# A change to a kernel

A Trainium2 kernel in Tile for eight cores. Each change is traced through the code before it is run; then its result is given, and at the end why.

## The inputs

From the reference program:

~~~python
kernel_name = 'mk_seq_postln_d1_jaxref_r8_20e676'
_drawn_inputs = setup_float32
def setup_float32(seed: int=0):
    np.random.seed(seed)
    _w = jnp.asarray
    def _L0_attn_setup():
        import jax, jax.numpy as jnp
        import numpy as np
        N_HEAD = 32
        ROPE_BASE = 10000.0
        def _rope_cos_sin(T, n_elem, dtype):
            theta = 1.0 / ROPE_BASE ** (jnp.arange(0, n_elem, 2, dtype=dtype) / n_elem)
            seq_idx = jnp.arange(T, dtype=dtype)
            idx_theta = jnp.outer(seq_idx, theta)
            idx_theta2 = jnp.concatenate([idx_theta, idx_theta], axis=-1)
            return (jnp.cos(idx_theta2), jnp.sin(idx_theta2))
        def _apply_rope(x, cos, sin):
            d2 = x.shape[-1] // 2
            rot = jnp.concatenate([-x[..., d2:], x[..., :d2]], axis=-1)
            return x * cos + rot * sin
        key = jax.random.key(0)
        k1, k2, k3, k4 = jax.random.split(key, 4)
        B, T, C = (1, 256, 512)
        s_in = 1.0 / np.sqrt(C)
        return {'x': jax.random.normal(k1, (B, T, C), jnp.float32), 'w_attn': jax.random.normal(k2, (3 * C, C), jnp.float32) * s_in, 'w_proj': jax.random.normal(k3, (C, C), jnp.float32) * s_in, 'adapter_wte': jax.random.normal(k4, (10, C), jnp.float32), 'gating': jnp.ones((1,), jnp.float32)}
    _L0_attn_in = _L0_attn_setup()
    def _L0_ffn_setup():
        import jax, jax.numpy as jnp
        import numpy as np
        TOP_K = 2
        SCALING = 32.0 / 64.0
        key = jax.random.key(0)
        ks = jax.random.split(key, 6)
        Bsz, S, Din, Dout, R, E = (4, 256, 512, 512, 64, 16)
        x = jax.random.normal(ks[0], (Bsz, S, Din), dtype=jnp.float32)
        base_w = jax.random.normal(ks[1], (Dout, Din), dtype=jnp.float32) * 0.02
        base_b = jax.random.normal(ks[2], (Dout,), dtype=jnp.float32) * 0.02
        A = jax.random.normal(ks[3], (R, Din), dtype=jnp.float32) * (1.0 / np.sqrt(Din))
        B = jax.random.normal(ks[4], (E, Dout, R), dtype=jnp.float32) * 0.02
        router_w = jax.random.normal(ks[5], (E, Din), dtype=jnp.float32) * 0.02
        return {'x': x, 'base_w': base_w, 'base_b': base_b, 'A': A, 'B': B, 'router_w': router_w}
    _L0_ffn_in = _L0_ffn_setup()
    _d = {'L0_attn_x': _L0_attn_in['x'], 'L0_attn_w_attn': _L0_attn_in['w_attn'], 'L0_attn_w_proj': _L0_attn_in['w_proj'], 'L0_attn_adapter_wte': _L0_attn_in['adapter_wte'], 'L0_attn_gating': _L0_attn_in['gating'], 'L0_ffn_base_w': _L0_ffn_in['base_w'], 'L0_ffn_base_b': _L0_ffn_in['base_b'], 'L0_ffn_A': _L0_ffn_in['A'], 'L0_ffn_B': _L0_ffn_in['B'], 'L0_ffn_router_w': _L0_ffn_in['router_w']}
    _x0 = _d['L0_attn_x']
    _d['L0_attn_x'] = jax.random.normal(jax.random.fold_in(jax.random.key(0), 1), (2, 1024, 512), dtype=_x0.dtype)
    del _x0
    return _d
def setup_float32(seed=0):
    import zlib
    import numpy as np
    out = dict(_drawn_inputs(seed))
    spreads = {}
    factors = {'L0_ffn_base_b': 3.179}
    for name, (base, spread) in spreads.items():
        noise = np.random.default_rng([zlib.crc32(name.encode()), seed]).standard_normal(out[name].shape)
        drawn = base * np.exp(spread * noise) if base else spread * noise
        out[name] = jnp.asarray(drawn.astype(out[name].dtype))
    for name, factor in factors.items():
        out[name] = (out[name] * factor).astype(out[name].dtype)
    return out
def setup_inputs():
    return {k: jnp.asarray(v).astype(jnp.bfloat16) for k, v in setup_float32(0).items()}
~~~

## The kernel

This version passes the check below.

~~~python
import numpy as np
import ml_dtypes
import concourse.bass as bass
from concourse import mybir
from concourse.libnrt import (
    PhysicalAddress,
    get_dma_mask_from_physical,
    logical_to_physical_core_id,
)
BF = mybir.dt.bfloat16
F32 = mybir.dt.float32
I32 = mybir.dt.int32
U32 = mybir.dt.uint32
AF = mybir.ActivationFunctionType
ALU = mybir.AluOpType
AX = mybir.AxisListType
ET = mybir.EngineType
GROUPS = [list(range(8))]
BLOCKS = [(0, 512), (512, 512)]
CHUNKS = [(0, 512, 0), (512, 512, 1)]
LIMIT = 280.0 * 280.0
NEG = -1.0e30
WARM = 8
KEEP = 3
def input_shard_spec():
    return {"L0_attn_x": ("core_a", None, None)}
def _np_bf(a):
    return np.ascontiguousarray(a).astype(ml_dtypes.bfloat16)
def _constants():
    eye = np.eye(128, dtype=np.float32)
    rot = np.zeros((128, 256), np.float32)
    for h in range(8):
        for d in range(16):
            rot[16 * h + d, 32 * h + d] = 1.0
            if d < 8:
                rot[16 * h + d + 8, 32 * h + 16 + d] = -1.0
            else:
                rot[16 * h + d - 8, 32 * h + 16 + d] = 1.0
    dupsum = np.zeros((128, 128), np.float32)
    sumonly = np.zeros((128, 128), np.float32)
    duptop = np.zeros((128, 128), np.float32)
    for j in range(4):
        for d in range(16):
            for s in (0, 16):
                for t in (0, 16):
                    dupsum[32 * j + d + s, 32 * j + d + t] = 1.0
                sumonly[32 * j + d + s, 32 * j + d] = 1.0
                duptop[32 * j + d, 32 * j + d + s] = 1.0
    ones32 = np.zeros((128, 32), np.float32)
    for j in range(4):
        ones32[32 * j : 32 * j + 32, 8 * j : 8 * j + 8] = 1.0
    kk, qq = np.meshgrid(np.arange(128), np.arange(128), indexing="ij")
    mneg = np.where(kk > qq, NEG, 0.0)
    early = np.concatenate([eye, rot, dupsum, ones32, 0.5 * ones32], axis=1)
    selv = np.zeros((2, 128, 128), np.float32)
    for g in range(2):
        for j in range(4):
            for d in range(16):
                selv[g, 32 * j + d, 16 * (4 * g + j) + d] = 1.0
    lsel = np.zeros((2, 128, 8), np.float32)
    for g in range(2):
        for j in range(4):
            lsel[g, 32 * j + 16, 4 * g + j] = 1.0
    amask = np.zeros((128, 4), np.float32)
    for j in range(4):
        amask[32 * j : 32 * j + 32, j] = 1.0
    vmask = np.zeros((128, 128), np.float32)
    for h in range(8):
        vmask[10 * h : 10 * h + 10, 16 * h : 16 * h + 16] = 1.0
    late = np.concatenate(
        [selv[0], selv[1], lsel[0], lsel[1], amask, vmask, duptop, sumonly, mneg], axis=1
    )
    theta = 1.0 / 10000.0 ** (np.arange(0, 16, 2) / 16.0)
    ang = np.outer(np.arange(1024), theta)
    ang = np.concatenate([ang, ang], axis=1)
    tab = np.concatenate([np.cos(ang).T, np.sin(ang).T], axis=0)
    tab = np.concatenate([tab] * 4, axis=0)
    f = np.zeros((128, 21), np.float32)
    f[:, 0] = 1e-5
    f[:, 1] = ((np.arange(128) % 32) < 16).astype(np.float32)
    f[:, 2] = ((np.arange(128) % 32) == 16).astype(np.float32)
    f[:, 3] = ((np.arange(128) % 32) == 17).astype(np.float32)
    f[:, 4:20] = np.arange(16)[None, :]
    f[:, 20] = f[:, 3] * NEG
    return _np_bf(early), _np_bf(late), _np_bf(tab), f
def kernel(tc, ins, outs):
    nc = tc.nc
    with tc.sbuf_pool(name="sb", bufs=1) as pool, tc.sbuf_pool(name="rot", bufs=2) as rot, tc.psum_pool(
        name="ps", bufs=1
    ) as pp:
        with tc.manual_schedule(engines={ET.PE, ET.Activation, ET.DVE, ET.Pool, ET.SP}):
            _body(tc, nc, ins, outs, pool, rot, pp)
class Lane:
    def __init__(self, *gens):
        self.q = list(gens)
        self.kind = None
    def add(self, *gens):
        self.q.extend(gens)
    def _next(self):
        while self.q:
            try:
                self.kind = next(self.q[0])
                return
            except StopIteration:
                self.q.pop(0)
                self.kind = None
    def early(self):
        if self.kind == "A":
            self._next()
    def step(self):
        if self.kind != "A":
            self._next()
    def drain(self):
        while self.q:
            self._next()
def _body(tc, nc, ins, outs, pool, rot, pp):
    PE, ACT, DVE, PO, SP = nc.tensor, nc.scalar, nc.vector, nc.gpsimd, nc.sync
    c_early, c_late, c_tab, c_f = _constants()
    NE, NL = c_early.shape[1], c_late.shape[1]
    d_early = nc.inline_tensor(c_early, name="c_early")
    d_late = nc.inline_tensor(c_late, name="c_late")
    d_tab = nc.inline_tensor(c_tab, name="c_tab")
    d_f = nc.inline_tensor(c_f, name="c_f")
    d_mbig = nc.inline_tensor(
        _np_bf(np.where(np.arange(896)[None, :] - 384 > np.arange(128)[:, None], NEG, 0.0)), name="c_mbig"
    )
    x = ins["L0_attn_x"]
    w = ins["L0_attn_w_attn"]
    NC = len(CHUNKS)
    cst = pool.tile([128, NE], BF, name="cst")
    cl = pool.tile([128, NL], BF, name="cl")
    tab = pool.tile([128, 1024], BF, name="tab")
    mbig = pool.tile([128, 896], BF, name="mbig")
    cf = pool.tile([128, 21], F32, name="cf")
    xt = pool.tile([128, 8, 512], BF, name="xt")
    wn = pool.tile([128, 3, 512], BF, name="wn")
    wte = pool.tile([10, 512], BF, name="wte")
    gat = pool.tile([128, 1], BF, name="gat")
    xres = pool.tile([128, NC, 512], BF, name="xres")
    w2n = pool.tile([128, 4, 128], BF, name="w2n")
    bn = pool.tile([128, 4, 2, 64], BF, name="bn")
    arn = pool.tile([128, 512], BF, name="arn")
    rtn = pool.tile([16, 512], BF, name="rtn")
    biasb = pool.tile([128, 512], BF, name="biasb")
    SP.dma_start(out=cst[:], in_=d_early[:, :])
    for i in range(2):
        (ACT if i == 0 else SP).dma_start(out=xt[:, 2 * i : 2 * i + 2, :],
                                          in_=x[0, 256 * i : 256 * i + 256, :].rearrange("(t p) c -> p t c", p=128))
    pid_s = nc.partition_id(engines=[ET.SP, ET.Activation, ET.DVE])
    hg = pid_s % 4
    ACT.dma_start(
        out=wn[:],
        in_=w.rearrange("(s o) c -> o s c", s=3)[bass.ds(hg * 128, 128), :, :],
    )
    ACT.dma_start(out=tab[:], in_=d_tab[:, :])
    ACT.dma_start(out=cf[:], in_=d_f[:, :])
    SP.dma_start(out=wte[:], in_=ins["L0_attn_adapter_wte"][:, :])
    SP.dma_start(out=cl[:], in_=d_late[:, :])
    SP.dma_start(out=xt[:, 4:8, :], in_=x[0, 512:1024, :].rearrange("(t p) c -> p t c", p=128))
    SP.dma_start(out=gat[:], in_=ins["L0_attn_gating"][:].partition_broadcast(128))
    col = bass.ds(hg * 128, 128)
    with tc.If(pid_s < 4) as cmp:
        SP.dma_start(out=w2n[:], in_=ins["L0_attn_w_proj"].rearrange("(t p) c -> p t c", p=128)[:, :, col])
    with cmp.Else():
        SP.dma_start(out=w2n[:], in_=ins["L0_ffn_base_w"].rearrange("(t p) c -> p t c", p=128)[:, :, col])
    for e in range(2):
        SP.dma_start(
            out=bn[:, :, e, :],
            in_=ins["L0_ffn_B"][bass.ds(pid_s * 2 + e, 1), :, :].rearrange("e (t p) r -> p (e t) r", p=128),
        )
    SP.dma_start(out=arn[0:64, :], in_=ins["L0_ffn_A"][:, :])
    SP.dma_start(out=arn[64:128, :], in_=ins["L0_ffn_A"][:, :])
    SP.dma_start(out=rtn[:], in_=ins["L0_ffn_router_w"][:, :])
    for ci, (c0, cn, _) in enumerate(CHUNKS):
        T = cn // 4
        SP.dma_start(out=xres[:T, ci, :], in_=x[0, bass.ds(hg * T + c0, T), :])
    ident = cst[:, 0:128]
    o = 128
    rotm = cst[:, o : o + 256]; o += 256
    dupsum = cst[:, o : o + 128]; o += 128
    ones_q = cst[:, o : o + 32]; o += 32
    ones_k = cst[:, o : o + 32]; o += 32
    selv = [cl[:, 0:128], cl[:, 128:256]]
    lsel = [cl[:, 256:264], cl[:, 264:272]]
    o = 272
    amask = cl[:, o : o + 4]; o += 4
    vmask = cl[:, o : o + 128]; o += 128
    duptop = cl[:, o : o + 128]; o += 128
    sumonly = cl[:, o : o + 128]; o += 128
    mneg = cl[:, o : o + 128]; o += 128
    eps = cf[:, 0:1]
    mcol = cf[:, 1:2]
    ocol = cf[:, 2:3]
    hcol = cf[:, 3:4]
    hbig = cf[:, 20:21]
    iota16 = cf[:, 4:20]
    warm = pool.tile([128, 1], F32, name="warm")
    wz = pool.tile([128, 512], BF, name="wz")
    DVE.memset(warm[:], 1.0)
    DVE.memset(wz[:], 0.0)
    ACT.preload_act_table_set("natural_log_exp_and_others")
    xT = pool.tile([128, 4, 1024], BF, name="xT")
    wqT = pool.tile([128, 4, 256], BF, name="wqT")
    wkT = pool.tile([128, 4, 256], BF, name="wkT")
    wvT = pool.tile([128, 4, 128], BF, name="wvT")
    qa = [pool.tile([128, 1024], BF, name=f"qa{g}") for g in range(2)]
    ka = [pool.tile([128, 1024], BF, name=f"ka{g}") for g in range(2)]
    kd = [pool.tile([128, 1024], BF, name=f"kd{g}") for g in range(2)]
    odiag = [pool.tile([128, 1024], BF, name=f"odiag{g}") for g in range(2)]
    for g in range(2):
        PO.memset(odiag[g][:], 0.0)
    vaug = pool.tile([128, 8, 8, 32], BF, name="vaug")
    PO.memset(vaug[:, :, :, 16:32], 1.0)
    nmax = pool.tile([128, 1], F32, name="nmax")
    PO.memset(nmax[:], 0.0)
    acol = [pool.tile([128, 1], F32, name=f"acol{b}") for b in range(2)]
    for b in range(2):
        PO.memset(acol[b][:], 1.0)
    SP.dma_start(out=mbig[:], in_=d_mbig[:, :])
    SP.dma_start(out=biasb[:], in_=ins["L0_ffn_base_b"][:].partition_broadcast(128))
    wteT = pool.tile([128, 4, 8, 10], BF, name="wteT")
    akb = [[pool.tile([128, 4, 10], BF, name=f"akb{b}{g}") for g in range(2)] for b in range(2)]
    avb = pool.tile([80, 128], BF, name="avb")
    oa = pool.tile([128, 1024], BF, name="oa")
    wsh = pool.tile([128, 1024], BF, name="wsh")
    wall = pool.tile([128, 8, 1024], BF, name="wall")
    AT = pool.tile([128, 4, 128], BF, name="AT")
    RT = pool.tile([128, 4, 16], BF, name="RT")
    gbuf = [pool.tile([128, 8, 512], BF, name=f"gbuf{c}") for c in range(NC)]
    ysend = [pool.tile([128, 8, cn // 4], BF, name=f"ysend{c}") for c, (_, cn, _) in enumerate(CHUNKS)]
    yrecv = [pool.tile([128, 8, cn // 4], BF, name=f"yrecv{c}") for c, (_, cn, _) in enumerate(CHUNKS)]
    for gb in gbuf:
        PO.memset(gb[:], 0.0)
    wpT = lambda i: wall[:, i, 0:512]
    bwT = lambda i: wall[:, 4 + i, 0:512]
    BT = lambda p: wall[:, p, 512:1024]
    slots = {"a": 0, "b": 1, "f": 2, "n": 0}
    def at(bank, cols, dtype, name):
        n = cols if dtype == F32 else 2 * cols
        return pp.tile([128, n], dtype, name=f"{name}{bank}{'' if dtype == F32 else 'h'}", offset=bank * 2048)
    def mt(dtype=F32):
        return at(7, 512, dtype, "m")
    def ot(dtype=F32):
        return at(6, 512, dtype, "o")
    def st(dtype=F32):
        slots["n"] = (slots["n"] + 1) % 3
        return at(2 * slots["n"], 1024, dtype, "s")
    def f0(dtype=F32):
        return at(2 * slots["f"], 512, dtype, "f")
    def f1(dtype=F32):
        return at(2 * slots["f"] + 1, 512, dtype, "f")
    def warmup(n):
        t = mt()
        for _ in range(n):
            PE.matmul(t[:], lhsT=wz[:, 0:128], rhs=wz[:], start=True, stop=True)
    def prep_w():
        for s, dst in ((1, wkT), (0, wqT)):
            t = st()
            for kt in range(4):
                PE.matmul(t[:, kt * 256 : kt * 256 + 256], lhsT=wn[:, s, kt * 128 : kt * 128 + 128],
                          rhs=rotm, start=True, stop=True)
            DVE.tensor_copy(dst[:, 0:2, :].rearrange("p a b -> p (a b)"), t[:, 0:512])
            ACT.copy(dst[:, 2:4, :].rearrange("p a b -> p (a b)"), t[:, 512:1024])
    def prep_wv(al):
        t = al(BF)
        for kt in range(4):
            PE.transpose(t[:, kt * 128 : kt * 128 + 128], wn[:, 2, kt * 128 : kt * 128 + 128], ident)
        DVE.tensor_copy(wvT[:].rearrange("p a b -> p (a b)"), t[:, 0:512])
    def xtrans(bi, al, act):
        c0, cn = BLOCKS[bi]
        t0 = c0 // 128
        for half in range(2):
            t = al(BF)
            tt = t[:, 0:1024].rearrange("p (k i c) -> p k i c", k=4, i=2)
            for i in range(2):
                for kt in range(4):
                    PE.transpose(tt[:, kt, i, :], xt[:, t0 + 2 * half + i, kt * 128 : kt * 128 + 128], ident)
            dst = xT[:, :, c0 + 256 * half : c0 + 256 * half + 256]
            src = tt.rearrange("p k i c -> p k (i c)")
            if act == 2:
                ACT.copy(dst, src)
            elif act:
                ACT.copy(dst[:, 2:4], src[:, 2:4])
                DVE.tensor_copy(dst[:, 0:2], src[:, 0:2])
            else:
                DVE.tensor_copy(dst, src)
            yield
    flags = {}
    def proj_qk(bi, al, al2, first):
        c0, cn = BLOCKS[bi]
        sq = [rot.tile([128, 512], BF, name=f"sq{i}") for i in range(4)]
        kc = [rot.tile([128, 512], BF, name=f"kc{g}") for g in range(2)]
        def raw(wT, dst, off, g, s):
            t = al()
            for kt in range(4):
                PE.matmul(t[:, 0:cn], lhsT=wT[:, kt, g * 128 : g * 128 + 128],
                          rhs=xT[:, kt, c0 : c0 + cn], start=kt == 0, stop=kt == 3)
            if first:
                ACT.activation(s[:, 0:cn], t[:, 0:cn], AF.Square)
            DVE.tensor_tensor(out=dst[:, off : off + cn], in0=t[:, 0:cn], in1=tab[:, c0 : c0 + cn], op=ALU.mult)
            if not first:
                DVE.tensor_tensor(out=s[:, 0:cn], in0=dst[:, off : off + cn], in1=dst[:, off : off + cn], op=ALU.mult)
        def fold(g):
            t = al2()
            PE.matmul(t[:, 0:cn], lhsT=dupsum, rhs=kc[g][:, 0:cn], start=True, stop=True)
            if first:
                ACT.copy(ka[g][:, c0 : c0 + cn], t[:, 0:cn])
                DVE.tensor_copy(kd[g][:, c0 : c0 + cn], t[:, 0:cn])
            else:
                DVE.tensor_copy(ka[g][:, c0 : c0 + cn], t[:, 0:cn])
                PO.tensor_copy(kd[g][:, c0 : c0 + cn], ka[g][:, c0 : c0 + cn])
        raw(wkT, kc[0], 0, 0, sq[2])
        yield
        raw(wkT, kc[1], 0, 1, sq[3])
        fold(0)
        yield
        raw(wqT, qa[0], c0, 0, sq[0])
        fold(1)
        yield
        raw(wqT, qa[1], c0, 1, sq[1])
        yield
        o = ones_k if first else ones_q
        return sq, o, o
    def vproj(bi, al, act=False):
        c0, cn = BLOCKS[bi]
        t0, nt = c0 // 128, cn // 128
        t = al()
        for i in range(nt):
            for kt in range(4):
                PE.matmul(t[:, i * 128 : i * 128 + 128], lhsT=xT[:, kt, c0 + i * 128 : c0 + i * 128 + 128],
                          rhs=wvT[:, kt, :], start=kt == 0, stop=kt == 3)
        (ACT.copy if act else DVE.tensor_copy)(vaug[:, t0 : t0 + nt, :, 0:16], t[:, 0:cn].rearrange("p (t h d) -> p t h d", t=nt, h=8))
        yield
    def bound(bi, al, sqs):
        sq, oq, ok = sqs
        c0, cn = BLOCKS[bi]
        DVE.memset(nmax[0:64, :], 0.0)
        t = al()
        for i in range(4):
            PE.matmul(t[32 * i : 32 * i + 32, 0:cn], lhsT=oq if i < 2 else ok, rhs=sq[i][:, 0:cn], start=True, stop=True)
        mx = rot.tile([128, 1], F32, name="mx")
        DVE.tensor_reduce(out=mx[:], in_=t[:, 0:cn], axis=AX.X, op=ALU.max)
        nb = rot.tile([128, 1], BF, name="nb")
        DVE.tensor_tensor(out=nb[:], in0=nmax[:], in1=mx[:], op=ALU.max)
        DVE.tensor_copy(nmax[:], nb[:])
        yield
        t = al(BF)
        PE.transpose(t[0:1, 0:128], nb[:], ident)
        m2 = rot.tile([1, 2], F32, name="m2")
        DVE.tensor_reduce(out=m2[:], in_=t[0:1, 0:128].rearrange("p (a b) -> p a b", a=2), axis=AX.X, op=ALU.max)
        flag = rot.tile([1, 1], I32, name="flag")
        DVE.tensor_scalar(out=flag[:], in0=m2[:, 0:1], scalar1=m2[:, 1:2], scalar2=LIMIT, op0=ALU.mult, op1=ALU.is_gt)
        if bi:
            DVE.tensor_tensor(out=flag[:], in0=flag[:], in1=flags[bi - 1][:], op=ALU.max)
        flags[bi] = flag
        yield
    def adapter_prep(mt):
        t = mt(BF)
        for kt in range(4):
            PE.transpose(t[:, kt * 10 : kt * 10 + 10], wte[:, kt * 128 : kt * 128 + 128], ident[0:10, 0:10])
        DVE.tensor_copy(wteT[:], t[:, 0:40].rearrange("p (k a) -> p k a", k=4).unsqueeze(2).to_broadcast([128, 4, 8, 10]))
        gatf = pool.tile([128, 1], F32, name="gatf")
        DVE.tensor_copy(gatf[:], gat[:])
        yield
        t = mt()
        for g in range(2):
            for kt in range(4):
                PE.matmul(t[:, g * 10 : g * 10 + 10], lhsT=wkT[:, kt, g * 128 : g * 128 + 128],
                          rhs=wteT[:, kt, 0, :], start=kt == 0, stop=kt == 3)
        akt = pool.tile([128, 20], BF, name="akt")
        DVE.tensor_copy(akt[:], t[:, 0:20])
        yield
        t = mt()
        for kt in range(4):
            PE.matmul(t[0:80, 0:128], lhsT=wteT[:, kt, :, :].rearrange("p a b -> p (a b)"), rhs=wvT[:, kt, :],
                      start=kt == 0, stop=kt == 3)
        DVE.scalar_tensor_tensor(out=avb[:], in0=t[0:80, 0:128], scalar=gatf[0:80, :], in1=vmask[0:80, :],
                                 op0=ALU.mult, op1=ALU.mult)
        yield
        t = mt()
        PE.matmul(t[:, 0:20], lhsT=duptop, rhs=akt[:], start=True, stop=True)
        for b, g in ((0, 0), (0, 1), (1, 0), (1, 1)):
            DVE.scalar_tensor_tensor(out=akb[b][g][:], in0=t[:, g * 10 : g * 10 + 10].unsqueeze(1).to_broadcast([128, 4, 10]),
                                     scalar=acol[b][:], in1=amask.unsqueeze(2).to_broadcast([128, 4, 10]),
                                     op0=ALU.mult, op1=ALU.mult)
        yield
    def adapter_block(bi, mt):
        c0, cn = BLOCKS[bi]
        t0, nt = c0 // 128, cn // 128
        t = mt()
        pa = rot.tile([128, 4, 8, 10], F32, name="pa")
        mx = rot.tile([128, 4, 8], F32, name="amx")
        for i in range(nt):
            for g in range(2):
                PE.matmul(t[:, i * 80 + g * 40 : i * 80 + g * 40 + 40],
                          lhsT=qa[g][:, c0 + i * 128 : c0 + i * 128 + 128],
                          rhs=akb[bi][g][:].rearrange("p a b -> p (a b)"), start=True, stop=True)
        v = t[:, 0 : nt * 80].rearrange("p (t h k) -> p t h k", t=nt, h=8)
        DVE.tensor_reduce(out=mx[:, 0:nt], in_=v, axis=AX.X, op=ALU.max)
        DVE.tensor_tensor(out=pa[:, 0:nt], in0=v, in1=mx[:, 0:nt].unsqueeze(3).to_broadcast([128, nt, 8, 10]), op=ALU.subtract)
        yield "A"
        pe_ = rot.tile([128, 4, 8, 10], BF, name="pe_")
        ACT.activation(pe_[:, 0:nt].rearrange("p t h k -> p (t h k)"), pa[:, 0:nt].rearrange("p t h k -> p (t h k)"),
                       AF.Exp, scale=1.0 / float(np.sqrt(512.0)))
        yield
        sm = rot.tile([128, 4, 8], F32, name="asm")
        DVE.tensor_reduce(out=sm[:, 0:nt], in_=pe_[:, 0:nt], axis=AX.X, op=ALU.add)
        DVE.reciprocal(sm[:, 0:nt], sm[:, 0:nt])
        pn = rot.tile([128, 4, 8, 10], BF, name="pn")
        DVE.tensor_tensor(out=pn[:, 0:nt], in0=pe_[:, 0:nt], in1=sm[:, 0:nt].unsqueeze(3).to_broadcast([128, nt, 8, 10]), op=ALU.mult)
        yield
        t = mt(BF)
        for i in range(nt):
            PE.transpose(t[0:80, i * 128 : i * 128 + 128], pn[:, i].rearrange("p h k -> p (h k)"), ident)
        paT = rot.tile([80, 512], BF, name="paT")
        DVE.tensor_copy(paT[:, 0:cn], t[0:80, 0:cn])
        yield
        t = mt()
        PE.matmul(t[:, 0:cn], lhsT=avb[:], rhs=paT[:, 0:cn], start=True, stop=True)
        DVE.tensor_copy(oa[:, c0 : c0 + cn], t[:, 0:cn])
        oadone.add(bi)
        yield
    def wprep(mt):
        t = mt(BF)
        for ot in range(4):
            PE.transpose(t[:, ot * 128 : ot * 128 + 128], w2n[:, ot, :], ident)
            PE.transpose(t[:, 512 + ot * 128 : 512 + ot * 128 + 128], bn[:, ot].rearrange("p e r -> p (e r)"), ident)
        DVE.tensor_copy(wsh[:], t[:])
        with tc.collective(replica_groups=GROUPS, shared_outs=[wall[:]], sems=1, alternate_barrier_sems=True) as cc:
            (r,) = cc.sems
            inc = cc.remote_dma_broadcast_einops(wall[:], wsh[:], remote_sem=r, repeat="R p f -> S p R f")
            cc.wait_inc(r, inc, acquire=[wall[:]])
        yield
        t = mt(BF)
        for it in range(4):
            PE.transpose(t[:, it * 128 : it * 128 + 128], arn[:, it * 128 : it * 128 + 128], ident)
        for it in range(4):
            PE.transpose(t[:, 512 + it * 16 : 512 + it * 16 + 16], rtn[:, it * 128 : it * 128 + 128], ident[0:16, 0:16])
        DVE.tensor_copy(AT[:].rearrange("p a b -> p (a b)"), t[:, 0:512])
        DVE.tensor_copy(RT[:].rearrange("p a b -> p (a b)"), t[:, 512:576])
        yield
    def guard(bi):
        c0, cn = BLOCKS[bi]
        t0, nt = c0 // 128, cn // 128
        if bi:
            warmup(3)
        rv = nc.values_load(flags[bi][0:1, 0:1], skip_runtime_bounds_check_because="the flag is 0 or 1")
        with tc.If(rv > 0):
            DVE.tensor_copy(acol[bi][:], mcol)
            for g in range(2):
                t = st()
                PE.matmul(t[:, 0:cn], lhsT=sumonly, rhs=qa[g][:, c0 : c0 + cn], start=True, stop=True)
                DVE.tensor_scalar(out=qa[g][:, c0 : c0 + cn], in0=t[:, 0:cn], scalar1=hcol, scalar2=None, op0=ALU.add)
                DVE.tensor_scalar(out=ka[g][:, 0 : c0 + cn], in0=ka[g][:, 0 : c0 + cn], scalar1=mcol, scalar2=ocol,
                                  op0=ALU.mult, op1=ALU.add)
                DVE.tensor_scalar(out=kd[g][:, c0 : c0 + cn], in0=kd[g][:, c0 : c0 + cn], scalar1=0.0, scalar2=hbig,
                                  op0=ALU.mult, op1=ALU.add)
            with tc.For_i(0, nt, 1) as i:
                off = i * 128 + c0
                qi = rot.tile([128, 2, 128], BF, name="g_qi", bufs=1)
                ki = rot.tile([128, 2, 128], BF, name="g_ki", bufs=1)
                qh = rot.tile([128, 2, 4, 128], BF, name="g_qh", bufs=1)
                vi = rot.tile([128, 8, 32], BF, name="g_vi", bufs=1)
                mi = rot.tile([128, 512], BF, name="g_mi", bufs=1)
                mp = rot.tile([128, 2, 4, 32], BF, name="g_mp", bufs=1)
                mq = rot.tile([128, 1], F32, name="g_mq", bufs=1)
                am = amask.unsqueeze(2).to_broadcast([128, 4, 128])
                for g in range(2):
                    DVE.tensor_copy(qi[:, g, :], qa[g][:, bass.ds(off, 128)])
                    DVE.tensor_copy(ki[:, g, :], ka[g][:, bass.ds(off, 128)])
                    DVE.tensor_tensor(out=qh[:, g], in0=qi[:, g, :].unsqueeze(1).to_broadcast([128, 4, 128]), in1=am, op=ALU.mult)
                DVE.tensor_copy(vi[:], vaug[:, bass.ds(i + t0, 1), :, :].rearrange("p a h d -> p (a h) d"))
                DVE.tensor_copy(mi[:], mbig[:, bass.ds(384 - i * 128, 512)])
                DVE.memset(mp[:], 0.0)
                for h in range(8):
                    g, j = h // 4, h % 4
                    t = st()
                    for s in range(0, c0 + cn, 512):
                        own = s == c0
                        PE.matmul(t[:, s : s + 512], lhsT=qh[:, g, j, :], rhs=ka[g][:, s : s + 512], start=True, stop=not own)
                        if own:
                            PE.matmul(t[:, s : s + 512], lhsT=ident, rhs=mi[:], start=False, stop=True)
                    DVE.tensor_reduce(out=mq[:], in_=t[:, 0 : c0 + cn], axis=AX.X, op=ALU.max)
                    DVE.tensor_scalar(out=mp[:, g, j, 16:17], in0=mq[:], scalar1=-1.0, scalar2=None, op0=ALU.mult)
                for g in range(2):
                    t = st()
                    PE.matmul(t[:, 0:128], lhsT=ident, rhs=qi[:, g, :], start=True, stop=False)
                    PE.matmul(t[:, 0:128], lhsT=mp[:, g].rearrange("p a b -> p (a b)"), rhs=ident, start=False, stop=True)
                    DVE.tensor_copy(qi[:, g, :], t[:, 0:128])
                    DVE.tensor_copy(qa[g][:, bass.ds(off, 128)], qi[:, g, :])
                    DVE.tensor_tensor(out=qh[:, g], in0=qi[:, g, :].unsqueeze(1).to_broadcast([128, 4, 128]), in1=am, op=ALU.mult)
                    t = st()
                    PE.matmul(t[:, 0:512], lhsT=ki[:, g, :], rhs=qh[:, g].rearrange("p a b -> p (a b)"), start=True, stop=False)
                    for j in range(4):
                        PE.matmul(t[:, j * 128 : j * 128 + 128], lhsT=ident, rhs=mneg, start=False, stop=j == 3)
                    pd = rot.tile([128, 4, 128], BF, name="g_pd", bufs=1)
                    ACT.activation(pd[:].rearrange("p a b -> p (a b)"), t[:, 0:512], AF.Exp, scale=0.25)
                    t = st()
                    for j in range(4):
                        PE.matmul(t[:, j * 128 : j * 128 + 128], lhsT=vi[:, 4 * g : 4 * g + 4, :].rearrange("p a b -> p (a b)"),
                                  rhs=pd[:, j, :], start=True, stop=True)
                    for j in range(4):
                        DVE.tensor_copy(odiag[g][32 * j : 32 * j + 32, bass.ds(off, 128)],
                                        t[32 * j : 32 * j + 32, j * 128 : j * 128 + 128])
    def units(ci):
        c0, cn, _ = CHUNKS[ci]
        t0, nt = c0 // 128, cn // 128
        segs = [(t0 + i, i * 128, cn - i * 128) for i in range(nt)]
        if t0:
            segs = [(0, 0, cn)] + segs + [(kt, 0, cn) for kt in range(1, t0)]
        out, cur, used = [], [], 0
        for kt, q0, n in segs:
            while n:
                diag = kt >= t0 and q0 == (kt - t0) * 128
                m = min(128 if diag else n, 512 - used)
                cur.append((kt, q0, m, used, diag))
                q0, n, used = q0 + m, n - m, used + m
                if used == 512:
                    out.append((512, cur))
                    cur, used = [], 0
        if cur:
            out.append((used, cur))
        return out
    def idle_mm(n, t):
        for _ in range(n):
            PE.matmul(t[:, 0:512], lhsT=wz[:, 0:128], rhs=wz[:], start=False, stop=False)
    opened = [False]
    osb = {}
    oadone = set()
    obs = [None]
    pend = []
    def s_unit(ci, g, b):
        c0 = CHUNKS[ci][0]
        slots["b"], slots["f"] = slots["f"], slots["b"]
        S = [at(2 * slots["a"], 1024, F32, "s"), at(2 * slots["b"], 1024, F32, "s")]
        nseg = len(b[1])
        for i, (kt, q0, n, col, diag) in enumerate(b[1]):
            lk = kd if diag else ka
            for pr in range(2):
                for hh in range(2):
                    j = 2 * pr + hh
                    PE.matmul(S[pr][:, hh * 512 + col : hh * 512 + col + n],
                              lhsT=lk[g][32 * j : 32 * j + 32, kt * 128 : kt * 128 + 128],
                              rhs=qa[g][32 * j : 32 * j + 32, c0 + q0 : c0 + q0 + n],
                              start=i == 0, stop=i == nseg - 1, tile_position=(32 * j, 0))
        return S
    def exp_unit(S, b):
        P = [rot.tile([128, 2, 512], BF, name=f"P{pr}", bufs=4) for pr in range(2)]
        for pr in range(2):
            ACT.activation(P[pr][:, :, 0 : b[0]], S[pr][:].rearrange("p (a b) -> p a b", a=2)[:, :, 0 : b[0]],
                           AF.Exp, scale=0.25)
            for kt, q0, n, col, diag in b[1]:
                if diag:
                    v = P[pr][:, :, col : col + 128]
                    PO.affine_select(out=v, in_=v, pattern=[[0, 2], [1, 128]], base=0, channel_multiplier=-1,
                                     compare_op=ALU.is_ge, fill=0.0)
        return P
    def pv_unit(ci, g, b, P, first, last):
        cn = CHUNKS[ci][1]
        ns = len(b[1])
        opened[0] = not last
        if first:
            obs[0] = ot()
        obank = obs[0]
        for si, (kt, q0, n, col, diag) in enumerate(b[1]):
            for j in range(4):
                PE.matmul(obank[32 * j : 32 * j + 32, q0 : q0 + n], lhsT=vaug[:, kt, 4 * g + j, :],
                          rhs=P[j // 2][:, j % 2, col : col + n], start=first and si == 0, stop=last and si == ns - 1,
                          tile_position=(0, 32 * j))
        if last:
            ob = rot.tile([128, 512], BF, name=f"ob{g}")
            c0 = CHUNKS[ci][0]
            DVE.tensor_tensor(out=ob[:, 0:cn], in0=obank[:, 0:cn], in1=odiag[g][:, c0 : c0 + cn], op=ALU.add)
            osb[ci, g] = ob
    def attention(ci, lanes, flush=False):
        bl = units(ci)
        for g in range(2):
            for bi, b in enumerate(bl):
                S = s_unit(ci, g, b)
                for ln in lanes:
                    ln.early()
                P = exp_unit(S, b)
                if opened[0]:
                    idle_mm(KEEP if ci else 1, obs[0])
                for ln in lanes:
                    ln.step()
                if len(pend) > 1:
                    pv_unit(*pend.pop(0))
                pend.append((ci, g, b, P, bi == 0, bi == len(bl) - 1))
        if flush:
            while pend:
                pv_unit(*pend.pop(0))
    def normalize(ci, al, al2):
        c0, cn, _ = CHUNKS[ci]
        T = cn // 4
        nt = cn // 128
        tl = al()
        for i in range(nt):
            for g in range(2):
                PE.matmul(tl[:, i * 8 : i * 8 + 8], lhsT=osb[ci, g][:, i * 128 : i * 128 + 128], rhs=lsel[g],
                          start=g == 0, stop=g == 1)
        rl = rot.tile([128, 4, 8], F32, name="rl")
        DVE.reciprocal(rl[:, 0:nt].rearrange("p a b -> p (a b)"), tl[:, 0 : nt * 8])
        rx = rot.tile([128, 4, 8, 16], BF, name="rx")
        DVE.tensor_copy(rx[:, 0:nt], rl[:, 0:nt].unsqueeze(3).to_broadcast([128, nt, 8, 16]))
        tv = al2()
        for g in range(2):
            PE.matmul(tv[:, 0:cn], lhsT=selv[g], rhs=osb[ci, g][:, 0:cn], start=g == 0, stop=g == 1)
        yv = rot.tile([128, 512], BF, name="yv")
        (ACT.copy if ci == NC - 1 else DVE.tensor_copy)(yv[:, 0:cn], tv[:, 0:cn])
        yield
        while CHUNKS[ci][2] not in oadone:
            yield
        tr = al()
        for i in range(nt):
            PE.matmul(tr[:, i * 128 : i * 128 + 128], lhsT=rx[:, i].rearrange("p a b -> p (a b)"), rhs=ident,
                      start=True, stop=True)
        DVE.tensor_tensor(out=yv[:, 0:cn], in0=tr[:, 0:cn], in1=yv[:, 0:cn], op=ALU.mult)
        for half in range(2):
            DVE.tensor_tensor(out=ysend[ci][:, 4 * half : 4 * half + 4, :].rearrange("p a b -> p (a b)"),
                              in0=yv[:, 0:cn], in1=oa[:, c0 : c0 + cn], op=ALU.add)
        with tc.collective(replica_groups=GROUPS, shared_outs=[yrecv[ci][:]], sems=1, alternate_barrier_sems=True) as cc:
            (r,) = cc.sems
            inc = cc.remote_dma_broadcast_einops(yrecv[ci][:], ysend[ci][:].rearrange("p a b -> p (a b)"), remote_sem=r,
                                                 rearrange="R p (S t) -> S p R t")
            cc.wait_inc(r, inc, acquire=[yrecv[ci][:]])
        for _ in range(2 if ci < NC - 1 else 1):
            yield
    def layernorm(t, T, out, pre):
        st_ = rot.tile([128, 1, 6], F32, name=pre + "st")
        DVE.bn_stats(out=st_[:T, 0, :], in_=t)
        mv = rot.tile([128, 2], F32, name=pre + "mv")
        DVE.bn_aggr(out=mv[:T], in_=st_[:T])
        yield "A"
        rs = rot.tile([128, 1], F32, name=pre + "rs")
        ACT.activation(rs[:T], mv[:T, 1:2], AF.Ln, bias=eps[:T])
        ACT.activation(rs[:T], rs[:T], AF.Exp, scale=-0.5)
        yield
        DVE.tensor_scalar(out=out, in0=t, scalar1=mv[:T, 0:1], scalar2=rs[:T], op0=ALU.subtract, op1=ALU.mult)
    def tail(ci, al, sh, sh2):
        c0, cn, _ = CHUNKS[ci]
        T = cn // 4
        ys = rot.tile([128, 4, 128], BF, name="ys")
        bsel = (pid_s // 4) * 4
        DVE.tensor_copy(ys[:, :, 0:T], yrecv[ci][:, bass.ds(bsel, 4), :])
        t = al()
        PE.matmul(t[:T, 0:512], lhsT=ident[0:T, 0:T], rhs=xres[:T, ci, :], start=True, stop=False)
        if ci == NC - 1:
            idle_mm(6, t)
        for i in range(4):
            PE.matmul(t[:T, 0:512], lhsT=ys[:, i, 0:T], rhs=wpT(i), start=False, stop=i == 3)
        if ci == NC - 1:
            warmup(6)
        x1 = rot.tile([128, 512], BF, name="x1")
        yield from layernorm(t[:T, 0:512], T, x1[:T], "a")
        x1b = rot.tile([128, 512], BF, name="x1b")
        PO.tensor_tensor(out=x1b[:T], in0=x1[:T], in1=biasb[:T], op=ALU.add)
        yield
        t = sh(BF)
        for i in range(4):
            PE.transpose(t[:, i * T : i * T + T], x1[:T, i * 128 : i * 128 + 128], ident[0:T, 0:T])
        x1T = rot.tile([128, 4, 128], BF, name="x1T")
        DVE.tensor_copy(x1T[:, :, 0:T], t[:, 0 : 4 * T].rearrange("p (a b) -> p a b", a=4))
        yield
        t = sh()
        if ci == NC - 1:
            warmup(1)
        for i in range(4):
            PE.matmul(t[:T, 0:16], lhsT=x1T[:, i, 0:T], rhs=RT[:, i, :], start=i == 0, stop=i == 3)
        last = ci == NC - 1
        th = sh2() if last else t
        for i in range(4):
            PE.matmul(th[:, 128 : 128 + T], lhsT=AT[:, i, :], rhs=x1T[:, i, 0:T], start=i == 0, stop=i == 3)
        lo = t[:, 0:16]
        if not last:
            lo = rot.tile([128, 16], F32, name="lo")
            DVE.tensor_copy(lo[:T], t[:T, 0:16])
        m8 = rot.tile([128, 8], F32, name="m8")
        DVE.max(out=m8[:T], in_=lo[:T])
        i8 = rot.tile([128, 8], U32, name="i8")
        if last:
            DVE.max_index(out=i8[:T], in_max=m8[:T], in_values=lo[:T])
        nm = rot.tile([128, 1], F32, name="nm")
        DVE.tensor_scalar(out=nm[:T], in0=m8[:T, 0:1], scalar1=-1.0, scalar2=None, op0=ALU.mult)
        if ci < NC - 1:
            h2 = rot.tile([128, 128], BF, name="h2")
            DVE.tensor_copy(h2[:, 0:T], t[:, 128 : 128 + T])
        yield "A"
        ex = rot.tile([128, 16], F32, name="ex")
        zz = rot.tile([128, 1], F32, name="zz")
        ACT.activation(ex[:T], lo[:T], AF.Exp, bias=nm[:T], accum_out=zz[:T])
        if last:
            h2 = rot.tile([128, 128], BF, name="h2")
            ACT.copy(h2[:, 0:T], th[:, 128 : 128 + T])
        if not last:
            DVE.max_index(out=i8[:T], in_max=m8[:T], in_values=lo[:T])
        i2 = rot.tile([128, 2], F32, name="i2")
        DVE.tensor_copy(i2[:T], i8[:T, 0:2])
        mk = rot.tile([128, 16], F32, name="mk")
        DVE.tensor_scalar(out=mk[:T], in0=iota16[:T], scalar1=i2[:T, 0:1], scalar2=None, op0=ALU.is_equal)
        DVE.scalar_tensor_tensor(out=mk[:T], in0=iota16[:T], scalar=i2[:T, 1:2], in1=mk[:T], op0=ALU.is_equal, op1=ALU.add)
        s12 = rot.tile([128, 1], F32, name="s12")
        DVE.scalar_tensor_tensor(out=ex[:T], in0=ex[:T], scalar=1.0, in1=mk[:T], op0=ALU.mult, op1=ALU.mult,
                                 accum_out=s12[:T])
        DVE.tensor_scalar(out=zz[:T], in0=zz[:T], scalar1=1e-6, scalar2=s12[:T], op0=ALU.mult, op1=ALU.add)
        comb = rot.tile([128, 16], BF, name="comb")
        DVE.reciprocal(zz[:T], zz[:T])
        DVE.tensor_scalar(out=comb[:T], in0=ex[:T], scalar1=zz[:T], scalar2=0.5, op0=ALU.mult, op1=ALU.mult)
        mm = [(x1T[:, i, 0:T], bwT(i)) for i in range(4)] + [(ident[0:T, 0:T], x1b[:T, :])]
        if ci == NC - 1:
            tz = al()
            for i, (l, r) in enumerate(mm):
                PE.matmul(tz[:T, 0:512], lhsT=l, rhs=r, start=i == 0, stop=False)
            idle_mm(3, tz)
        yield
        ut = rot.tile([128, 8, 128], BF, name="ut")
        for p0 in range(0, 8, 4):
            t = (sh if p0 == 0 else sh2)()
            for p in range(4):
                for e in range(2):
                    k = 2 * (p0 + p) + e
                    PE.matmul(t[64 * e : 64 * e + 64, p * T : p * T + T], lhsT=comb[:T, k : k + 1].to_broadcast([T, 64]),
                              rhs=ident[0:T, 0:T], start=True, stop=True, tile_position=(0, 64 * e))
            DVE.tensor_tensor(out=ut[:, p0 : p0 + 4, 0:T], in0=t[:, 0 : 4 * T].rearrange("p (a b) -> p a b", a=4),
                              in1=h2[:, 0:T].unsqueeze(1).to_broadcast([128, 4, T]), op=ALU.mult)
        yield
        if ci < NC - 1:
            tz = al()
            for i, (l, r) in enumerate(mm):
                PE.matmul(tz[:T, 0:512], lhsT=l, rhs=r, start=i == 0, stop=False)
                if i == 2:
                    yield
            yield
        t = tz
        if ci == NC - 1:
            idle_mm(2, tz)
        for p in range(8):
            PE.matmul(t[:T, 0:512], lhsT=ut[:, p, 0:T], rhs=BT(p), start=False, stop=p == 7)
            if p == 3 and ci < NC - 1:
                yield
        x2 = rot.tile([128, 512], BF, name="x2")
        yield from layernorm(t[:T, 0:512], T, x2[:T], "b")
        gb = gbuf[ci]
        with tc.collective(replica_groups=GROUPS, shared_outs=[gb[:]], sems=1, alternate_barrier_sems=True) as cc:
            (r,) = cc.sems
            for arm in tc.SwitchCoreId([ET.Pool], n=128):
                rank = arm.logical % 8
                base = arm.logical - rank
                me = int(arm) % 128
                tgt = logical_to_physical_core_id(base, arm.node_id_4)
                pa = PhysicalAddress.from_phys(tgt, node_id=arm.node_id_4)
                cc.remote_dma(gb[:T, rank, :], x2[:T, :], remote_sem=r, pid=pa.pnc, routing_id=pa.rid,
                              dma_engine_mask=get_dma_mask_from_physical(me, tgt))
                if rank == 0:
                    inc = sum(
                        bin(get_dma_mask_from_physical(logical_to_physical_core_id(base + q, arm.node_id_4), tgt)).count("1")
                        for q in range(8)
                    )
                    cc.wait_inc(r, inc, acquire=[gb[:]])
        for b in range(2):
            (SP if b == 0 or ci < NC - 1 else ACT).dma_start(
                out=outs[0][b, c0 : c0 + cn, :].rearrange("(j p) c -> p j c", p=T),
                in_=gb[:T, 4 * b : 4 * b + 4, :],
            )
        yield
    def run(gen):
        while True:
            try:
                next(gen)
            except StopIteration as e:
                return e.value
    def idle(n):
        for _ in range(n):
            yield
    warmup(WARM)
    run(xtrans(0, st, 1))
    prep_w()
    sqs = run(proj_qk(0, st, st, True))
    b0 = bound(0, st, sqs)
    next(b0)
    prep_wv(mt)
    xg = xtrans(1, st, 2)
    next(xg)
    run(b0)
    run(xg)
    run(vproj(0, st, True))
    guard(0)
    def block1():
        sqs = yield from proj_qk(1, f0, f1, False)
        yield from bound(1, f0, sqs)
    def ready(ci):
        while (ci, 1) not in osb:
            yield
        yield
    la = Lane(block1(), vproj(1, f0))
    lb = Lane(wprep(mt), adapter_prep(mt))
    attention(0, [la, lb])
    while la.q:
        la._next()
        lb._next()
    guard(1)
    lb.add(adapter_block(0, mt), adapter_block(1, f1))
    lt = Lane(ready(0), normalize(0, f0, f1), tail(0, mt, f0, f1))
    attention(1, [lt, lb], flush=True)
    lb.drain()
    lb = lt
    nz = normalize(1, st, st)
    next(nz)
    next(nz)
    lb.drain()
    run(nz)
    run(tail(1, ot, st, st))
~~~

## The check

Each version is built for the chip and then run in the instruction-level simulator with its race detector on. The run must end, and the outputs must be finite and agree with the reference within bounds. A version can fail by a data race, a semaphore race, a deadlock, NaN or inf, wrong values, a read of memory that it has not written, or a refusal by the build. The simulator fills memory that was never written with NaN and refuses most reads of bytes that still belong to an earlier tile. Tile gives a tile its slot at its first write; tiles of one tag take their slots in the order in which the code first writes them, while other ready work may be reordered; a deadlock over slots is found when the kernel is built.

## Change 1, to the kernel above

~~~diff
--- before.py
+++ after.py
@@ -21,7 +21,7 @@
 LIMIT = 280.0 * 280.0
 NEG = -1.0e30
 WARM = 8
-KEEP = 3
+KEEP = 2
 def input_shard_spec():
     return {"L0_attn_x": ("core_a", None, None)}
 def _np_bf(a):
@@ -249,10 +249,10 @@
         return at(2 * slots["f"], 512, dtype, "f")
     def f1(dtype=F32):
         return at(2 * slots["f"] + 1, 512, dtype, "f")
-    def warmup(n):
-        t = mt()
+    def warmup(n, al=None):
+        t = (al or mt)()
         for _ in range(n):
-            PE.matmul(t[:], lhsT=wz[:, 0:128], rhs=wz[:], start=True, stop=True)
+            PE.matmul(t[:, 0:512], lhsT=wz[:, 0:128], rhs=wz[:], start=True, stop=True)
     def prep_w():
         for s, dst in ((1, wkT), (0, wqT)):
             t = st()
@@ -384,7 +384,7 @@
                                      scalar=acol[b][:], in1=amask.unsqueeze(2).to_broadcast([128, 4, 10]),
                                      op0=ALU.mult, op1=ALU.mult)
         yield
-    def adapter_block(bi, mt):
+    def adapter_block(bi, mt, evac=False):
         c0, cn = BLOCKS[bi]
         t0, nt = c0 // 128, cn // 128
         t = mt()
@@ -396,6 +396,10 @@
                           lhsT=qa[g][:, c0 + i * 128 : c0 + i * 128 + 128],
                           rhs=akb[bi][g][:].rearrange("p a b -> p (a b)"), start=True, stop=True)
         v = t[:, 0 : nt * 80].rearrange("p (t h k) -> p t h k", t=nt, h=8)
+        if evac:
+            DVE.tensor_copy(pa[:, 0:nt], v)
+            v = pa[:, 0:nt]
+            yield
         DVE.tensor_reduce(out=mx[:, 0:nt], in_=v, axis=AX.X, op=ALU.max)
         DVE.tensor_tensor(out=pa[:, 0:nt], in0=v, in1=mx[:, 0:nt].unsqueeze(3).to_broadcast([128, nt, 8, 10]), op=ALU.subtract)
         yield "A"
@@ -624,7 +628,7 @@
             inc = cc.remote_dma_broadcast_einops(yrecv[ci][:], ysend[ci][:].rearrange("p a b -> p (a b)"), remote_sem=r,
                                                  rearrange="R p (S t) -> S p R t")
             cc.wait_inc(r, inc, acquire=[yrecv[ci][:]])
-        for _ in range(2 if ci < NC - 1 else 1):
+        for _ in range(3 if ci < NC - 1 else 1):
             yield
     def layernorm(t, T, out, pre):
         st_ = rot.tile([128, 1, 6], F32, name=pre + "st")
@@ -650,7 +654,9 @@
         for i in range(4):
             PE.matmul(t[:T, 0:512], lhsT=ys[:, i, 0:T], rhs=wpT(i), start=False, stop=i == 3)
         if ci == NC - 1:
-            warmup(6)
+            warmup(6, sh2)
+        else:
+            yield
         x1 = rot.tile([128, 512], BF, name="x1")
         yield from layernorm(t[:T, 0:512], T, x1[:T], "a")
         x1b = rot.tile([128, 512], BF, name="x1b")
@@ -664,7 +670,7 @@
         yield
         t = sh()
         if ci == NC - 1:
-            warmup(1)
+            warmup(1, sh2)
         for i in range(4):
             PE.matmul(t[:T, 0:16], lhsT=x1T[:, i, 0:T], rhs=RT[:, i, :], start=i == 0, stop=i == 3)
         last = ci == NC - 1
@@ -736,7 +742,7 @@
             idle_mm(2, tz)
         for p in range(8):
             PE.matmul(t[:T, 0:512], lhsT=ut[:, p, 0:T], rhs=BT(p), start=False, stop=p == 7)
-            if p == 3 and ci < NC - 1:
+            if p in (3, 7) and ci < NC - 1:
                 yield
         x2 = rot.tile([128, 512], BF, name="x2")
         yield from layernorm(t[:T, 0:512], T, x2[:T], "b")
@@ -799,14 +805,18 @@
         la._next()
         lb._next()
     guard(1)
-    lb.add(adapter_block(0, mt), adapter_block(1, f1))
+    lb.add(adapter_block(0, mt), adapter_block(1, f1, True))
     lt = Lane(ready(0), normalize(0, f0, f1), tail(0, mt, f0, f1))
-    attention(1, [lt, lb], flush=True)
+    attention(1, [lb, lt], flush=True)
     lb.drain()
     lb = lt
     nz = normalize(1, st, st)
     next(nz)
     next(nz)
-    lb.drain()
+    lb._next()
+    lb._next()
     run(nz)
-    run(tail(1, ot, st, st))
+    lc = Lane(tail(1, ot, st, st))
+    while lb.q or lc.q:
+        lc._next()
+        lb._next()
~~~

### Trace

1. The diff, hunk by hunk.
 - `KEEP` 3→2: fewer `idle_mm` matmuls into `obs[0]`, bank 6.
 - `warmup(n, al=None)`: the target may be any allocator, and the write is `t[:, 0:512]`.
 - `adapter_block(..., evac)`: copies the scores from PSUM to `pa`, yields, then reduces from `pa`.
 - `normalize`: three trailing yields for chunk 0.
 - `tail`: both warmups go to `sh2`; chunk 0 yields before its first layernorm, holding bank 7.
 - `tail`: a further yield at p==7, `tz` held in bank 7.
 - Driver: `evac=True` for block 1, lanes become `[lb, lt]`, two `lb._next()` replace a drain, and `tail(1)` is interleaved with the rest of `tail(0)`.

2. `KEEP`: `idle_mm` multiplies zeros with `start=False`, only while `opened[0]` is true. Two additions of zero instead of three change no value. Closed.

3. `warmup`: `mt()` gives 512 F32 columns, so `t[:, 0:512]` is the same write. Through `st` the tile is 1024 columns over two banks, and 0:512 stays in the first, so the one-bank limit that the Trainium skill's PSUM page states for a matmul output is kept. `wz` is zeroed by `DVE.memset` at the start.

4. `evac`: `DVE.tensor_copy(pa[:, 0:nt], v)` writes [128,4,8,10] F32 from PSUM to SBUF. The maximum then reads `pa`, and the subtraction writes `pa` over itself with identical access patterns. Both SBUF inputs start at partition 0. `pa` is written under its own name before the reduce reads it, and `exp` reads it afterwards; the values match the earlier form.

5. Can a yield now leave a live tile in the floating slot? `s_unit` swaps `slots["b"]` and `slots["f"]`, so an `f0`/`f1` tile must be consumed before the next unit. The steps need counting. `units(1)` covers 512+1280+1536 = 3328 columns, hence 7 units per g and 14 iterations. Two pv units are pending from chunk 0, so `osb[0,1]` is set at the end of iteration 1, after its steps.

6. The first iterations, with `lb` ahead of `lt`. The old `lb` work is finished before `attention(1)`: six steps reach the last yield of `adapter_prep` and the `while la.q` loop ends it.
 - Iter 0: `adapter_block(0)` to "A", bank 7; `lt` yields in `ready`.
 - Iter 1: early runs exp, step makes `pn`; `lt` still in `ready`.
 - Iter 2: `paT`; `ready` makes its final yield.
 - Iter 3: `oa` block 0, `oadone` = {0}; `normalize(0)` uses `f0` and `f1`, both read before its yield, while `lb` is on bank 7.
 - Iter 4: `adapter_block(1)` fills `f1` and evacuates it in the same step; `normalize` uses `f0` and sends `yrecv[0]`, first trailing yield.

7. Middle iterations.
 - Iter 5: `lb` reduces from SBUF, "A"; `lt` second yield.
 - Iter 6: exp and `pn`; third yield.
 - Iter 7: `lb` transposes into `f1` and copies; `tail(0)` takes `mt()`, bank 7, and reaches the new `else: yield`.
 - Iter 8: `oa` block 1, `oadone` gains 1; layernorm statistics, "A".
 - Iter 9: `lb` empties; early does Ln and Exp, step writes `x1` and `x1b`.
 Does anything else allocate bank 7 between iterations 7 and 9? Block 0 of the adapter left it in iteration 3, block 1 uses `f1`, and `guard(1)` ran earlier. Bank 7 stays with `tail(0)`.

8. Last iterations.
 - Iter 10: `x1T` through `f0`, consumed.
 - Iter 11: router and `AT` products in `f0`; `lo` and `h2` are copied to SBUF before "A".
 - Iter 12: early reads only SBUF; step makes `ut` from `f0` and `f1`, both read before the yield.
 - Iter 13: `tz = mt()`, matmuls 0 to 2, yield.
 After the flush `tail(0)` therefore needs only `tz` in bank 7, and never `f0` or `f1` again. The suspicion that its floating slot meets the `st` rotation of the final phase falls away.

9. The final phase. `lb.drain()` finds an empty lane, and `oadone` holds 1, so the second `next(nz)` passes the while and issues the `yrecv[1]` collective. The two `lb._next()` run matmuls 3 and 4 on `tz`, then p 0 to 3 of `BT`. `run(nz)` only ends the generator. The loop then goes:
 - 1: `tail(1)` on `ot` bank 6, `warmup(6, sh2)` in an `st` bank, statistics; `tail(0)` does p 4 to 7.
 - 2: Ln/Exp; statistics of `tz`.
 - 3: `x1`, `x1b`; Ln/Exp.
 - 4: `x1T` through `st`; `x2`, the `gb0` collective and output DMAs.
 - 5: router; `lb` ends.
 Does a warmup clear the accumulation bits of bank 7 while `tz` is open? On the PSUM page a first matmul clears its whole bank × quadrants, but both warmups now land in banks 0 to 5. `idle_mm(6, t)` targets bank 6.

10. `tail(1)` router tiles: `t` takes slot n, the warmup n+1, `th` n+2, so `lo = t[:, 0:16]` and `th` survive the "A" yield. The `ut` tiles take n and n+1 after `ex` has read `lo`. At that point `lb` is empty.

11. Slots in `rot` (2 bufs): `x1`, `x1T`, `x2`, `ast`, `bst`, `ys`, `ut` and the rest are allocated at most once by each tail, at most two in all. No third tile waits for a slot held by an interleaved peer.

12. Collectives: the order is weights, `yrecv[0]`, `yrecv[1]`, `gb0`, `gb1`. Under the earlier code `tail(0)` stopped at the p==3 yield in iteration 13, so its `gb0` also followed `yrecv[1]`. The alternation of barrier semaphores therefore pairs the same collectives. The DVE read of `yrecv[1]` now precedes `gb0`; the sends it needs were issued before it on every core, and Pool's `x1b` of `tail(1)` precedes the `gb0` wait. No cycle forms among the cores.

13. Weighing: the riskiest new access is the layernorm read of `tz` in bank 7 while `tail(1)` warms the PE; `warmup(6, sh2)` and `warmup(1, sh2)` close it. The step counts keep every floating tile inside one step. The forecast is that the version passes, with a small remainder for the collective machinery whose lines are not printed.

Verdict before the run: it passes the check (chance of passing: 88 in 100).

### Result

The version passed the check.

## Why change 1 passed

A near version deadlocked:

~~~text
concourse.bass_interp.DeadlockException: Deadlock detected!
Tile m7_1506 (needed by I-1507, InstMatmult from kernel.py::255) is waiting for a slot of tag 'offset=14336 bytes=2048 bufs=1 align_bytes=32' of pool 'ps' (bufs=1); all of that tag's slots are held by m7_1430.
If the tiles on a line above must be live at the same time, raise bufs= for their tag or give some of them another tag.
If tiles on the same bytes must be live at the same time, give one of them other bytes, for example with offset= or a larger ring window.
Core 0, ins I-1508, InstMatmult from kernel.py::255 deadlocked waiting for instruction I-1507, InstMatmult from kernel.py::255 to start in instruction I-1508
[cut]
~~~

From that version to this one:

~~~diff
--- before.py
+++ after.py
@@ -250,8 +250,8 @@
     def f1(dtype=F32):
         return at(2 * slots["f"] + 1, 512, dtype, "f")
-    def warmup(n):
-        t = mt()
+    def warmup(n, al=None):
+        t = (al or mt)()
         for _ in range(n):
-            PE.matmul(t[:], lhsT=wz[:, 0:128], rhs=wz[:], start=True, stop=True)
+            PE.matmul(t[:, 0:512], lhsT=wz[:, 0:128], rhs=wz[:], start=True, stop=True)
     def prep_w():
         for s, dst in ((1, wkT), (0, wqT)):
@@ -655,5 +655,5 @@
             PE.matmul(t[:T, 0:512], lhsT=ys[:, i, 0:T], rhs=wpT(i), start=False, stop=i == 3)
         if ci == NC - 1:
-            warmup(6)
+            warmup(6, sh2)
         else:
             yield
@@ -671,5 +671,5 @@
         t = sh()
         if ci == NC - 1:
-            warmup(1)
+            warmup(1, sh2)
         for i in range(4):
             PE.matmul(t[:T, 0:16], lhsT=x1T[:, i, 0:T], rhs=RT[:, i, :], start=i == 0, stop=i == 3)
~~~

The place most easily broken is bank 7 in the final phase. The driver no longer drains `tail(0)` before `tail(1)`; the two now alternate. `tail(0)` opens `tz = al()` with `al` equal to `mt`, which is bank 7, and still needs it for the `BT(p)` matmuls and the statistics of `layernorm`. `tail(1)` is written between those pieces, and its warmup used to call `mt()`.

The near version shows the result. `m7_1506`, needed by a matmul in the warmup line, waits for the slot of tag `offset=14336`, which is 7 × 2048, with `bufs=1`, held by `m7_1430`. The holder is likely `tz` of `tail(0)`: its remaining matmuls are written after the warmup on the same PE queue, so its release waits behind the matmul that waits for it. The message shows the next PE instruction stuck behind that one.

The lines that differ, `t = (al or mt)()` with `warmup(6, sh2)` and `warmup(1, sh2)`, put the warmup in an `st` slot, banks 0 to 5. The rest of `tail(1)` uses `ot` and `st`, so nothing written while `tz` is open asks for bank 7. That the tag has one slot, and that the slot is held, comes from the message; that a tile gives up its slot only after its last access is Tile's rule.

On a chip. No chip run of this version is shown, and a pass in the simulator leaves that open.

The trace in hindsight. The forecast was right. Step 9 decided it by placing both warmups in banks 0 to 5, and step 13 named `warmup(6, sh2)` as the closing line. The placements in step 9 are true, but its question, "Does a warmup clear the accumulation bits of bank 7 while `tz` is open?", names the wrong hazard: with `mt()` no bits would be cleared, because the build stops on the slot, as the near version's message shows. Recounted: 3328 columns and 7 units per g, 14 iterations, and `tz` first written in iteration 13 all hold. The result settles the doubts over the floating slots in steps 5 to 8 for the check's run. Step 12 rested partly on unprinted collective machinery; the pass settles it for the simulator. If its "`gb0` wait" means `cc.wait_inc`, that call holds no engine: it only declares the count, and later accesses of `gb`, here the output DMAs, wait for it.

To carry over. When a change interleaves two generators that were run one after the other, list every allocation one makes, helpers such as a warmup included, while the other holds a `bufs=1` bank across a yield.
